# A change to a kernel

A Trainium2 kernel in raw Bass. Each change is traced through the code before it is run; then its result is given, and at the end why.

## The inputs

From the reference program:

~~~python
kernel_name = 'mk_flamingo_gated_d4_seqx_r8_0932b4'
~~~

The reference program's inputs, by name, type and shape:

~~~text
x: float32 [32, 56, 128]
ctx_1024: float32 [32, 1500, 128]
fside_1x16xSxS2_0: float32 [1, 16, 56, 1500]
mask_Bx1xSxS2_ik1: int32 [32, 1, 56, 1500]
mask_Bx1xSxS2_fk0: float32 [32, 1, 56, 1500]
g_xattn: float32 [4]
g_ffn: float32 [4]
L0_xattn_W_q: float32 [128, 128]
L0_xattn_b_q: float32 [128]
L0_xattn_W_k: float32 [128, 128]
L0_xattn_b_k: float32 [128]
L0_xattn_W_v: float32 [128, 128]
L0_xattn_b_v: float32 [128]
L0_xattn_W_o: float32 [128, 128]
L0_xattn_b_o: float32 [128]
L0_ffn_fast_b: float32 [16, 16]
L0_ffn_w_fc: float32 [512, 128]
L0_ffn_w_proj: float32 [128, 512]
L0_ffn_u: float32 [512, 16]
L0_ffn_v: float32 [16, 128]
L0_ffn_gate: float32 []
L1_xattn_w_q: float32 [128, 128]
L1_xattn_w_k: float32 [128, 128]
L1_xattn_w_v: float32 [128, 128]
L1_xattn_w_o: float32 [128, 128]
L1_ffn_gate_weight: float32 [8, 128]
L1_ffn_shared_gate_up: float32 [1876, 128]
L1_ffn_shared_down: float32 [128, 938]
L1_ffn_experts_gate_up: float32 [8, 1876, 128]
L1_ffn_experts_down: float32 [8, 128, 938]
L2_xattn_wq: float32 [128, 1024]
L2_xattn_wk: float32 [128, 1024]
L2_xattn_wv: float32 [128, 1024]
L2_xattn_wo: float32 [1024, 128]
L2_xattn_bo: float32 [128]
L2_xattn_w1: float32 [128, 512]
L2_xattn_b1: float32 [512]
L2_xattn_w2: float32 [512, 128]
L2_xattn_b2: float32 [128]
L2_xattn_ln1_g: float32 [128]
L2_xattn_ln1_b: float32 [128]
L2_xattn_ln2_g: float32 [128]
L2_xattn_ln2_b: float32 [128]
L2_ffn_router_w: float32 [8, 128]
L2_ffn_router_b: float32 [8]
L2_ffn_expert_weights: float32 [8, 128, 128]
L3_xattn_Wq: float32 [128, 128]
L3_xattn_bq: float32 [128]
L3_xattn_Wk: float32 [128, 128]
L3_xattn_bk: float32 [128]
L3_xattn_Wv: float32 [128, 128]
L3_xattn_bv: float32 [128]
L3_xattn_Wo: float32 [128, 128]
L3_xattn_bo: float32 [128]
L3_ffn_router_w: float32 [128, 8]
L3_ffn_router_b: float32 [8]
L3_ffn_expert_w: float32 [8, 128, 128]
L3_ffn_expert_b: float32 [8, 128]
~~~

## The kernel

This version passes the check below. Parts that the changes do not touch are left out, as marked.

~~~python
import itertools
import math
from contextlib import ExitStack
import numpy as np
import concourse.bass as bass
from concourse import mybir
F32 = mybir.dt.float32
I32 = mybir.dt.int32
BF16 = mybir.dt.bfloat16
ALU = mybir.AluOpType
ACT = mybir.ActivationFunctionType
AX = mybir.AxisListType
B, S, KEYS, D = 32, 56, 1500, 128
T = B * S
# ... lines 15 to 19 left out
HP = H // 2
CH, KC = 12, 125
THIRD = KEYS // 3
# ... lines 23 to 35 left out
def wait(eng, sem, count):
    if isinstance(count, int) and count <= 0:
        return
    eng.wait_ge(sem, count)
# ... lines 40 to 47 left out
def is_at(n, where):
    return isinstance(n, int) and n == where
# ... lines 50 to 89 left out
def norm(nc, g, name, gate=None, out=None, twice=None, only_y=None):
    r = scope(nc, name)
    with r.ctx:
# ... lines 93 to 98 left out
        py = r.ps("py", [128, NQ, 512])
# ... lines 100 to 104 left out
        with nc.Block() as block:
# ... lines 106 to 125 left out
            def _(dve):
                if gate is not None or only_y:
                    for q in range(NQ):
# ... lines 129 to 133 left out
                        dve.scalar_tensor_tensor(xq, py[0:PAIR, q, :], g.gates[:, gate:gate + 1], xq,
                                                 ALU.mult, ALU.add).then_inc(x_ready, 1)
# ... lines 136 to 138 left out
                for rd in range(rounds):
# ... lines 140 to 154 left out
                    for t in range(TILES):
                        dve.tensor_scalar(xn[:, t, :], src[:, t, :], mv[:, t, 0:1], rs[:, t:t + 1],
                                          ALU.subtract, ALU.mult).then_inc(xn_ready, 1)
# ... lines 158 to 187 left out
def turned_attention(nc, g, name, a, w, mode):
    r = scope(nc, name)
    add = mode == "add"
    with r.ctx:
# ... lines 192 to 215 left out
        (const_in, ones_ready, bias_ready, q_turned, q_ready, q_split, q_stored, q_in_even, q_in_odd, blocks_ready,
         ctx_in_even, ctx_in_odd, k_turned, high_ready, rest_ready, mid_ready, low_ready, k_stored, k_in_even, k_in_odd,
         v_turned, v_ready, mask_in_even, mask_in_odd, push_ready, scores_ready, logits_ready, neg_ready, dve_lowered, act_lowered,
         pt_ready, exp_ready, pv_ready, mixed_ready, sums_ready, inv_ready, attn_ready, y_ready, y_copied) = (
            r.sem(n) for n in (
                "const_in", "ones_ready", "bias_ready", "q_turned", "q_ready", "q_split", "q_stored", "q_in_even",
                "q_in_odd", "blocks_ready", "ctx_in_even", "ctx_in_odd", "k_turned", "high_ready", "rest_ready",
                "mid_ready", "low_ready", "k_stored", "k_in_even", "k_in_odd", "v_turned", "v_ready", "mask_in_even", "mask_in_odd",
                "push_ready", "scores_ready", "logits_ready", "neg_ready", "dve_lowered", "act_lowered", "pt_ready",
# ... lines 225 to 227 left out
        k_in, mask_in = (k_in_even, k_in_odd), (mask_in_even, mask_in_odd)
# ... lines 229 to 237 left out
        with nc.Block() as block:
            @block.sync
            def _(sp):
# ... lines 241 to 245 left out
                def load_mask(n):
                    wait(sp, logits_ready, (n - 1) * 2 * HP)
                    for i in range(2):
                        sp.dma_start(shift[i * S:(i + 1) * S, n % 2, :], w["mask"][n]).then_inc(mask_in[n % 2], 16)
# ... lines 250 to 254 left out
                def pack_keys(n):
# ... lines 256 to 259 left out
                    wait(sp, scores_ready, (n - 1) * 2 * HP)
                    if add and n > 1:
                        load_mask(n)
                    for i, part in enumerate(K_PART):
                        if n > 1:
                            sp.wait_ge(scores_ready, 2 * ((n - 1) * HP + i))
# ... lines 266 to 269 left out
                if add:
                    load_mask(0)
                    load_mask(1)
# ... lines 273 to 287 left out
            def _(pool):
# ... lines 289 to 296 left out
                pool.tensor_scalar(bq[:], bq[:], scale, None, ALU.mult).then_inc(bias_ready, 1)
                def push(n):
                    pool.wait_ge(mask_in[n % 2], (n // 2 + 1) * 32)
                    pool.tensor_scalar(shift[:, n % 2, :], shift[:, n % 2, :], -1000000.0, None,
                                       ALU.mult).then_inc(push_ready, 1)
                def blocks(n):
                    pool.wait_ge(q_in[n % 2], (n // 2 + 1) * NPART * 16)
                    wait(pool, scores_ready, (n - 1) * 2 * HP)
                    pool.tensor_tensor(q_blocks[:, n % 2, :, :, :],
                                       q_now[:, n % 2, :, :].unsqueeze(2).broadcast_to((PACKED, HP, 2, S)),
                                       row_head[:].unsqueeze(1).unsqueeze(3).broadcast_to((PACKED, HP, 2, S)),
                                       ALU.mult).then_inc(blocks_ready, 1)
                def split(n):
                    for i in range(3):
                        cols = slice(i * THIRD, (i + 1) * THIRD)
# ... lines 312 to 331 left out
            def _(pe):
# ... lines 333 to 336 left out
                def keys(n, i):
                    if i == 0:
                        pe.wait_ge(ctx_in[n % 2], (n // 2 + 1) * 16)
                        wait(pe, v_ready, 3 * n)
                        wait(pe, y_copied, n - 3)
                    wait(pe, rest_ready, 3 * n + i)
                    pe.matmul(side[:, 0:THIRD], wk[:], ctx_t[:, n % 2, i * THIRD:(i + 1) * THIRD],
                              start=True, stop=True).then_inc(k_turned, 1)
                def values(n, b):
                    pe.wait_ge(rest_ready, 3 * n + 3)
                    wait(pe, v_ready, 3 * n + b)
# ... lines 348 to 351 left out
                def sums(n):
                    pe.wait_ge(mixed_ready, n + 1)
                    pe.wait_ge(v_ready, 3 * min(n + 4, B))
# ... lines 355 to 362 left out
                def score(n, p, h):
# ... lines 364 to 373 left out
                    last.then_inc(scores_ready, 1)
# ... lines 375 to 386 left out
                def weigh(n, grp, chunks):
                    if chunks[0] == 0:
                        pe.wait_ge(exp_ready, 3 * (n * HP + 4 * grp + 4))
                        pe.wait_ge(v_ready, 3 * (n + 1))
# ... lines 391 to 440 left out
            def _(act):
# ... lines 442 to 446 left out
                def keep(n, i):
                    act.wait_ge(k_turned, 3 * n + i + 1)
                    wait(act, k_stored, 16 * n)
                    act.activation(k_parts[:, 0, i * THIRD:(i + 1) * THIRD], side[:, 0:THIRD], ACT.Identity,
# ... lines 451 to 501 left out
            def _(dve):
                def keep(n, i):
                    cols = slice(i * THIRD, (i + 1) * THIRD)
# ... lines 505 to 508 left out
                    dve.scalar_tensor_tensor(k_rest[:, cols], side[:, 0:THIRD], bk[:], k_parts[:, 0, cols],
# ... lines 510 to 519 left out
                def hold_values(n, b):
# ... lines 521 to 523 left out
                    dve.tensor_tensor(v_columns(n, b),
                                      side[0:KC, :].rearrange("p (c h e) -> p c h e", c=4, e=2 * DH),
                                      bv[0:KC, :].rearrange("p (h e) -> p h e", e=2 * DH).unsqueeze(1).broadcast_to(
                                          (KC, 4, HP, 2 * DH)), ALU.add).then_inc(v_ready, 1)
                def shifted(n, p, h):
                    at = n * HP + p
                    dve.wait_ge(scores_ready, 2 * at + h + 1)
# ... lines 531 to 540 left out
                def negate(n, p):
                    dve.wait_ge(logits_ready, 2 * (n * HP + p) + 2)
                    dve.tensor_scalar(neg_top[:, n % 2, p:p + 1], tops[:, n % 2, p, 0:1], tops[:, n % 2, p, 1:2], -1.0,
                                      ALU.max, ALU.mult).then_inc(neg_ready, 1)
# ... lines 545 to 551 left out
                def normalise(n):
                    dve.wait_ge(inv_ready, n + 1)
                    wait(dve, y_ready, n)
                    dve.tensor_tensor(attn[:], mixed[:], inv[:], ALU.mult).then_inc(attn_ready, 1)
# ... lines 556 to 584 left out
PV_RING = 6
KEY_RING = 12
def masked_attention(nc, g, name, a, w):
    r = scope(nc, name)
    with r.ctx:
# ... lines 590 to 601 left out
        probs_t = r.sb("probs_t", [128, PV_RING, CH, PAIR])
        k_parts = r.sb("k_parts", [D, 2, 3, THIRD], BF16)
        masked = r.sb("masked", [PAIR, 2, KEYS], BF16)
        mask_in = r.sb("mask_in", [PAIR, THIRD], I32)
        out_t = r.sb("out_t", [KC, CH, S])
        q_blocks = r.sb("q_blocks", [PACKED, 2, HP, 2, S], BF16)
        good = r.sb("good", [128, 2, 512], I32)
        clean_late = r.sb("clean_late", [128, THIRD])
        mixed = r.sb("mixed", [128, 2 * PAIR])
        out_sum = r.sb("out_sum", [128, PAIR])
        tops = r.sb("tops", [PAIR, 2, HP, 2])
        neg_top = r.sb("neg_top", [PAIR, 2, HP])
        share = r.sb("share", [PAIR, HP])
        counted, floor = r.sb("counted", [PAIR, 2]), r.sb("floor", [PAIR, 2])
        zero = r.sb("zero", [128, 1])
        x_rows = g.x[:].rearrange("p t d -> p (t d)")
        logits.append(x_rows[:, 0:KEYS])
        q_now = x_rows[0:PACKED, KEYS:KEYS + HP * S].bitcast(BF16).rearrange("p (j a s) -> p j a s", j=2, a=HP)
        raw_k = g.xn_t[:, 0:2 * THIRD].rearrange("p (j k) -> p j k", j=2)
        clean_k = (g.xn_t[:, 2 * THIRD:3 * THIRD], clean_late[:])
        attn = g.xn_t[:, 3 * THIRD:3 * THIRD + 2 * PAIR]
        below = g.y_t[:, 0:512]
        raw_v = g.y_t[0:KC, 512:1536].rearrange("p (j k) -> p j k", j=2)
        y_now = g.y_t[:, 1536:1536 + S]
        wq = clean_late[:, 0:D]
        early = probs_t[:].rearrange("p a c q -> p (a c q)")
        q_parts = early[:, 0:3 * T // 2].bitcast(BF16).rearrange("p (a t) -> p a t", a=3)
        q_good = early[:, 3 * T // 2:5 * T // 2].bitcast(I32)
        q_below, q_t = early[:, 5 * T // 2:7 * T // 2], early[:, 7 * T // 2:9 * T // 2]
        q_raw = g.y_t
        scores = [r.ps(f"scores{i}", [128, 2, 512]) for i in range(2)]
        pt = [r.ps(f"pt{i}", [128, 512]) for i in range(2)]
        po, side = r.ps("po", [128, 512]), r.ps("side", [128, 512])
# ... lines 635 to 641 stand in the diff
            r.sem(n) for n in (
                "x_away", "const_in", "bias_in", "ones_ready", "clean_steps", "q_turned", "q_ready", "q_guarded",
# ... lines 644 to 650 stand in the diff
        q_in, k_stored = (q_in_even, q_in_odd), (k_stored_even, k_stored_odd)
        ctx_in, k_in = (ctx_in0, ctx_in1, ctx_in2), (k_in0, k_in1, k_in2)
        scale = 1.0 / math.sqrt(DH)
        NPART = len(K_PART)
        Q_CLEAN = 5
        consts = [(wk[:], w["wk"]), (wv[:], w["wv"]), (wo[:], w["wo_tiles"]), (row_head[:], a["c_row_head"]),
                  (tile_sum[:], a["c_tile_sum"]), (wq, w["wq"]), (bq[:], w["bq"]), (bk[:], w["bk"]), (bo[:], w["bo"]),
                  (bv[:], w["bv"].partition_broadcast(128))]
        nconst = 16 * len(consts)
        def third(i):
            return slice(i * THIRD, (i + 1) * THIRD)
        def v_columns(n, b):
            return v[:, n % 3, 4 * b:4 * b + 4, 0:HP * V1].rearrange("p c (h e) -> p c h e", e=V1)[:, :, :, 1:V1]
        def as_v(t):
            return t.rearrange("p (c h e) -> p c h e", c=4, e=2 * DH)
        with nc.Block() as block:
            @block.sync
            def _(sp):
                for dst, src in consts:
                    sp.dma_start(dst, src).then_inc(const_in, 16)
                sp.dma_start(a["x_scratch"], g.x[:]).then_inc(x_away, 16)
                def load_ctx(n, i):
                    wait(sp, v_turned, 3 * (n - 1) + i + 1)
                    sp.dma_start(ctx_t[:, third(i)], a["ctx_t"][n][:, third(i)]).then_inc(ctx_in[i], 16)
                def load_mask(n, i):
                    wait(sp, masked_ready, 3 * n + i)
                    for h in range(2):
                        sp.dma_start(mask_in[h * S:(h + 1) * S, :], w["mask"][n][:, third(i)]).then_inc(mask_loaded, 16)
                def load_mask_t(n):
                    wait(sp, out_ready, n)
                    sp.dma_start(out_t[:].bitcast(I32), w["mask_t"][n]).then_inc(mask_t_in, 16)
                def load_queries(n):
                    wait(sp, blocks_ready, n - 1)
# ... lines 684 to 686 left out
                def store_keys(n, i):
                    at = 3 * n + i
                    sp.wait_ge(low_ready, at + 1)
                    sp.dma_start(a["k_scratch"][n % 2].rearrange("a f k -> f a k")[:, :, third(i)],
                                 k_parts[:, at % 2, :, :]).then_inc(k_stored[at % 2], 16)
                def load_keys(n, h, some):
                    at = 2 * n + h
                    if some[0] == 0 and h == 0:
                        for j in range(2):
                            done = 3 * n + 2 - j
                            sp.wait_ge(k_stored[done % 2], 16 * (done // 2 + 1))
                    for i in some:
                        wait(sp, scores_ready, 8 * (at - 2) + i)
                        sp.dma_start(k_packed[16 * i:16 * i + 16, 4 * (at % 3):4 * (at % 3) + 4, :],
                                     a["k_scratch"][n % 2][K_PART[i]].rearrange("(p r) k -> r p k", r=16)[
                                         :, 4 * h:4 * h + 4, :]).then_inc(k_in[at % 3], 16)
                for i in range(3):
                    load_ctx(0, i)
                load_mask(0, 0)
                sp.dma_start(bias[:], a["bias"]).then_inc(bias_in, 16)
                for i in range(3):
                    store_keys(0, i)
                for i in range(3):
                    load_ctx(1, i)
                load_keys(0, 0, range(NPART))
                load_mask(0, 1)
                sp.wait_ge(q_split, 4)
                sp.wait_ge(x_away, 16)
                sp.dma_start(a["q_scratch"].rearrange("a f t -> f a t"), q_parts).then_inc(q_stored, 16)
                load_mask(0, 2)
                sp.wait_ge(q_stored, 16)
                load_queries(0)
                load_queries(1)
                load_keys(0, 1, range(NPART))
                for i in range(3):
                    store_keys(1, i)
                    load_ctx(2, i)
                load_mask(1, 0)
                for n in range(B):
                    if n + 1 < B:
                        load_keys(n + 1, 0, (0, 1))
                        load_mask(n + 1, 1)
                        load_keys(n + 1, 0, (2, 3))
                    load_mask_t(n)
                    if n + 1 < B:
                        load_mask(n + 1, 2)
                        load_keys(n + 1, 0, (4, 5))
                    if n + 2 < B:
                        load_mask(n + 2, 0)
                    if n > 1:
                        sp.wait_ge(y_copied, n - 1)
                        sp.dma_start(a["y_scratch"][:, (n - 2) * S:(n - 1) * S], y_now).then_inc(y_stored, 16)
                    for i in range(3):
                        if n + 1 < B:
                            load_keys(n + 1, 1, (2 * i, 2 * i + 1))
                        if n + 2 < B:
                            store_keys(n + 2, i)
                        if n + 3 < B:
                            load_ctx(n + 3, i)
                    if n + 2 < B:
                        load_queries(n + 2)
                for n in (B - 2, B - 1):
                    sp.wait_ge(y_copied, n + 1)
                    sp.dma_start(a["y_scratch"][:, n * S:(n + 1) * S], y_now).then_inc(y_stored, 16)
                sp.wait_ge(y_stored, 16 * B)
                sp.wait_ge(pt_ready, B * HP * 3)
                sp.wait_ge(blocks_ready, B)
                sp.dma_start(g.x[:], a["x_scratch"]).then_inc(x_away, 16)
                sp.dma_start(g.y_t[:], a["y_scratch"]).then_inc(x_away, 16)
                sp.wait_ge(x_away, 48)
            @block.gpsimd
            def _(pool):
                pool.memset(v[:], 1.0)
                pool.memset(zero[:], 0.0)
# ... lines 761 to 775 stand in the diff
                    pool.tensor_tensor(q_blocks[:, n % 2, :, :, :],
                                       q_now[:, n % 2, :, :].unsqueeze(2).broadcast_to((PACKED, HP, 2, S)),
# ... lines 778 to 807 stand in the diff
                    pool.wait_ge(rest_ready, at + 1)
                    pool.tensor_copy(k_parts[:, at % 2, 1, :], clean_k[at % 2]).then_inc(mid_ready, 1)
                    pool.wait_ge(mid_ready, at + 1)
                    pool.tensor_tensor(k_parts[:, at % 2, 2, :], clean_k[at % 2], k_parts[:, at % 2, 1, :],
                                       ALU.subtract).then_inc(low_ready, 1)
                def tidy(n):
                    guard(n, 0)
                    guard(n, 1)
                    split(n, 0)
                    guard(n, 2)
                    split(n, 1)
                    guard(n, 3)
# ... lines 820 to 848 stand in the diff
                        blocks(n + 1)
                    if n + 2 < B:
                        guard(n + 2, 4)
                        guard(n + 2, 5)
            @block.tensor
            def _(pe):
                pe.wait_ge(const_in, nconst)
                for q in range(NQ):
                    pe.matmul(scores[q // 2][:, q % 2, 0:QUAD], wq, g.xn_t[:, q * QUAD:(q + 1) * QUAD],
                              start=True, stop=True).then_inc(q_turned, 1)
                def keys(n, i):
                    pe.wait_ge(ctx_in[i], 16 * (n + 1))
                    if i == 0:
                        wait(pe, raw_v_ready, 3 * n)
                        wait(pe, y_copied, n - 3)
                    wait(pe, raw_k_ready, 3 * n + i)
                    pe.matmul(side[:, 0:THIRD], wk[:], ctx_t[:, third(i)], start=True, stop=True).then_inc(k_turned, 1)
                def values(n, b):
                    pe.wait_ge(raw_k_ready, 3 * n + 3)
                    wait(pe, raw_v_ready, 3 * n + b)
                    for c in range(4 * b, 4 * b + 4):
                        last = pe.matmul(side[0:KC, (c % 4) * D:(c % 4 + 1) * D], ctx_t[:, c * KC:(c + 1) * KC], wv[:],
                                         start=True, stop=True)
                    last.then_inc(v_turned, 1)
                def widen(n):
                    pe.wait_ge(po_read, n + 1)
                    pe.wait_ge(share_ready, n + 1)
                    for p in range(HP):
                        last = pe.matmul(po[32 * (p % 4):32 * (p % 4) + 32, (p // 4) * PAIR:(p // 4 + 1) * PAIR],
                                         share[:, p:p + 1].broadcast_to((PAIR, 32)), g.ident[0:PAIR, 0:PAIR],
                                         start=True, stop=True)
                    last.then_inc(share_wide, 1)
                def sums(n):
                    pe.wait_ge(mixed_ready, n + 1)
                    pe.wait_ge(raw_v_ready, 3 * min(n + 4, B))
# ... lines 884 to 891 left out
                def score(n, p, h):
# ... lines 893 to 896 left out
                    if p == 0 and h == 0:
                        pe.wait_ge(blocks_ready, n + 1)
                        pe.wait_ge(counted_ready, n + 1)
                    wait(pe, logits_ready, 2 * at + h - 1)
                    for b in range(2):
# ... lines 902 to 904 left out
                        last = pe.matmul(scores[h][0:PAIR, b, 0:QTR], pusher[:], masked[:, n % 2, cols],
                                         start=False, stop=True)
                    last.then_inc(scores_ready, 1)
# ... lines 908 to 916 left out
                def weigh(n, grp, chunks):
                    if chunks[0] == 0:
                        pe.wait_ge(exp_ready, 3 * (n * HP + 4 * grp + 4))
                        pe.wait_ge(v_ready, 3 * (n + 1))
# ... lines 921 to 931 left out
                def weigh_masked(n, grp):
                    if grp == 0:
                        pe.wait_ge(out_t_ready, n + 1)
                    for c in range(CH):
                        for j in range(4):
                            p = 4 * grp + j
                            last = pe.matmul(po[32 * j:32 * j + 32, 2 * PAIR + grp * S:2 * PAIR + (grp + 1) * S],
                                             v[:, n % 3, c, V1 * p:V1 * p + 32], out_t[:, c, :],
# ... lines 940 to 989 left out
            def _(act):
# ... lines 991 to 995 left out
                def keep(n, i):
# ... lines 997 to 1000 left out
                    wait(act, k_ready, at - 1)
                    act.activation(raw_k[:, at % 2, :], side[:, 0:THIRD], ACT.Identity, bias=bk[:]).then_inc(raw_k_ready, 1)
# ... lines 1003 to 1007 left out
                def exp(n, p, t):
# ... lines 1009 to 1011 left out
                    if t == 0:
                        done = at - PV_RING
                        if done >= 0:
                            act.wait_ge(pv_ready, done // 4 + 1)
# ... lines 1016 to 1019 left out
                def count(n):
                    act.wait_ge(masked_ready, 3 * n + 3)
                    act.activation(masked[:, n % 2, :], masked[:, n % 2, :], ACT.Copy,
                                   accum_out=counted[:, n % 2:n % 2 + 1]).then_inc(counted_ready, 1)
# ... lines 1024 to 1066 left out
                weigh_share(B - 1)
                mix(B - 1)
                finish(B - 1)
            @block.vector
            def _(dve):
                def clean_queries():
                    limit = -MASKED * scale
                    dve.wait_ge(q_ready, NQ)
                    dve.tensor_scalar(q_good, q_raw[:], 0.0, 0.0, ALU.mult, ALU.is_equal).then_inc(q_guarded, 1)
                    dve.tensor_scalar(q_below, q_raw[:], 0.0, -limit, ALU.min, ALU.max).then_inc(q_guarded, 1)
                    dve.tensor_scalar(q_t, q_raw[:], 0.0, limit, ALU.max, ALU.min).then_inc(q_guarded, 1)
                    dve.wait_ge(q_guarded, 3)
                    dve.tensor_tensor(q_t, q_t, q_below, ALU.add).then_inc(q_guarded, 1)
                    dve.wait_ge(q_guarded, 4)
                    dve.copy_predicated(q_t, q_good, q_raw[:]).then_inc(q_guarded, 1)
                    dve.wait_ge(q_guarded, Q_CLEAN)
                    dve.tensor_copy(q_parts[:, 0, :], q_t).then_inc(q_split, 1)
                    dve.wait_ge(q_split, 1)
                    dve.tensor_tensor(q_t, q_t, q_parts[:, 0, :], ALU.subtract).then_inc(q_split, 1)
                    dve.wait_ge(q_split, 2)
                    dve.tensor_copy(q_parts[:, 1, :], q_t).then_inc(q_split, 1)
                    dve.wait_ge(q_split, 3)
                    dve.tensor_tensor(q_parts[:, 2, :], q_t, q_parts[:, 1, :], ALU.subtract).then_inc(q_split, 1)
                def clean_bias():
                    is_nan, zeros = logits[0].bitcast(I32), logits[1]
                    dve.wait_ge(bias_in, 16)
                    dve.memset(zeros, 0.0).then_inc(clean_steps, 1)
                    dve.wait_ge(clean_steps, 1)
                    for p in range(HP):
                        at = bias[:, p, :]
                        dve.tensor_tensor(is_nan, at, at, ALU.not_equal).then_inc(clean_steps, 1)
                        dve.wait_ge(clean_steps, 3 * p + 2)
                        dve.copy_predicated(at, is_nan, zeros).then_inc(clean_steps, 1)
# ... lines 1100 to 1108 stand in the diff
                    if at > 1:
                        dve.wait_ge(k_stored[at % 2], 16 * (at // 2))
                    dve.tensor_copy(k_parts[:, at % 2, 0, :], clean_k[at % 2]).then_inc(high_ready, 1)
                    dve.wait_ge(high_ready, at + 1)
                    dve.tensor_tensor(clean_k[at % 2], clean_k[at % 2], k_parts[:, at % 2, 0, :],
                                      ALU.subtract).then_inc(rest_ready, 1)
                def keep_values(n, b):
                    dve.wait_ge(v_turned, 3 * n + b + 1)
                    if n == 0:
                        dve.wait_ge(q_guarded, Q_CLEAN)
                    wait(dve, v_ready, 3 * n + b - 1)
                    dve.tensor_tensor(as_v(raw_v[:, (3 * n + b + 3) % 2, :]), as_v(side[0:KC, :]),
                                      bv[0:KC, :].rearrange("p (h e) -> p h e", e=2 * DH).unsqueeze(1).broadcast_to(
# ... lines 1122 to 1127 stand in the diff
                    if i < 3:
                        take_keys(n, i)
                    else:
                        take_values(n, i - 3)
                def floors(n):
                    at = floor[:, n % 2:n % 2 + 1]
                    dve.wait_ge(counted_ready, n + 1)
                    dve.tensor_scalar(at, counted[:, n % 2:n % 2 + 1], 0.5, LOW, ALU.is_lt, ALU.mult).then_inc(floor_steps, 1)
                    dve.wait_ge(floor_steps, 2 * n + 1)
                    dve.tensor_scalar(at, at, MASKED, None, ALU.add).then_inc(floor_steps, 1)
                def shifted(n, p, h):
                    at = n * HP + p
                    dve.wait_ge(scores_ready, 2 * at + h + 1)
                    if h == 0:
                        wait(dve, pt_ready, 3 * (at - 2))
                        if p == 0:
                            dve.wait_ge(floor_steps, 2 * n + 2)
                    cols = slice(h * HALF, (h + 1) * HALF)
                    dve.tensor_tensor_reduce(
                        out=logits[at % 3][:, cols].rearrange("p (b k) -> p b k", b=2), in0=scores[h][0:PAIR, :, 0:QTR],
                        in1=bias[:, p, cols].rearrange("p (b k) -> p b k", b=2),
                        scale=1.0, scalar=floor[:, n % 2:n % 2 + 1], op0=ALU.add, op1=ALU.max,
                        accum_out=tops[:, n % 2, p, h:h + 1]).then_inc(logits_ready, 1)
                def negate(n, p):
                    dve.wait_ge(logits_ready, 2 * (n * HP + p) + 2)
                    dve.tensor_scalar(neg_top[:, n % 2, p:p + 1], tops[:, n % 2, p, 0:1], tops[:, n % 2, p, 1:2], -1.0,
                                      ALU.max, ALU.mult).then_inc(neg_ready, 1)
                def share_of(n):
                    dve.wait_ge(neg_ready, (n + 1) * HP)
                    wait(dve, share_wide, n)
                    dve.tensor_scalar(share[:], neg_top[:, n % 2, :], MASKED, 0.0, ALU.add, ALU.min).then_inc(share_arg, 1)
                def add_masked(n):
                    dve.wait_ge(share_wide, n + 1)
                    wait(dve, y_ready, n)
                    wide = po[:, 0:2 * PAIR].rearrange("p (g i s) -> p g i s", g=2, i=2)
                    dve.tensor_tensor(attn.rearrange("p (g i s) -> p g i s", g=2, i=2), wide,
                                      out_sum[:].rearrange("p (g s) -> p g s", g=2).unsqueeze(2).broadcast_to(
                                          (128, 2, 2, S)), ALU.mult).then_inc(share_used, 1)
                    dve.wait_ge(share_used, n + 1)
                    dve.tensor_tensor(mixed[:], mixed[:], attn, ALU.add).then_inc(mixed_ready, 1)
                def normalise(n):
                    dve.wait_ge(sums_ready, n + 1)
                    dve.reciprocal(attn, side[:, 0:2 * PAIR]).then_inc(attn_steps, 1)
                    dve.wait_ge(attn_steps, 3 * n + 1)
                    dve.tensor_tensor(attn, mixed[:], attn, ALU.mult).then_inc(attn_steps, 1)
                    dve.wait_ge(attn_steps, 3 * n + 2)
                    dve.tensor_tensor(mixed[:].bitcast(I32), attn, attn, ALU.not_equal).then_inc(attn_steps, 1)
                    dve.wait_ge(attn_steps, 3 * n + 3)
                    dve.copy_predicated(attn, mixed[:].bitcast(I32),
                                        zero[:].broadcast_to((128, 2 * PAIR))).then_inc(attn_ready, 1)
                dve.wait_ge(ones_ready, 2)
# ... lines 1179 to 1191 stand in the diff
                    for p in range(HP):
# ... lines 1193 to 1198 stand in the diff
                        if p == 0 and n > 0:
                            share_of(n - 1)
                        if p == 5 and n > 0:
                            add_masked(n - 1)
                        if p == 6 and n > 0:
                            normalise(n - 1)
                        if p == 7 and n + 1 < B:
                            floors(n + 1)
                        negate(n, p)
                share_of(B - 1)
                add_masked(B - 1)
                normalise(B - 1)
def hidden_layer(nc, r, block, src, up, down, chunks, rows, act_fn, put, psum, extra=None):
    up_ready, raw_free, h_ready, down_ready, y_used = (
        r.sem(n) for n in ("up_ready", "raw_free", "h_ready", "down_ready", "y_used"))
    h = r.sb("h", [rows, 2, QUAD])
    pu = [psum("pu0", [128, 512]), psum("pu1", [128, 512])]
    py = [psum("py0", [128, 512]), psum("py1", [128, 512])]
    items = [(q, k) for q in range(NQ) for k in range(chunks)]
    @block.tensor
    def _(pe):
        def add_down(i):
            q, k = items[i]
            pe.wait_ge(h_ready, i + 1)
            if k == 0:
                wait(pe, y_used, q - 1)
            pe.matmul(py[q % 2][:, 0:QUAD], down(k), h[:, i % 2, :], start=(k == 0),
                      stop=(k == chunks - 1)).then_inc(down_ready, 1)
        if extra is not None:
            extra["tensor"](pe)
        for i, (q, k) in enumerate(items):
            wait(pe, h_ready, i - 1)
            last = pe.matmul(pu[i % 2][0:rows, 0:QUAD], up(k), src[:, q * QUAD:(q + 1) * QUAD],
# ... lines 1232 to 1253 left out
def ternary(dve, chain, w, r, name, rows, cols):
    scale, half, neg = (r.sb(f"{name}_{n}", [128, rows]) for n in ("scale", "half", "neg"))
    below, tern = r.sb(f"{name}_below", [128, cols]), r.sb(f"{name}_tern", [128, cols])
    chain(dve.tensor_reduce(scale[:], w[:], AX.X, ALU.add, apply_absolute_value=True))
    chain(dve.tensor_scalar(scale[:], scale[:], 1.0 / cols, 1e-5, ALU.mult, ALU.max))
    chain(dve.tensor_scalar(half[:], scale[:], 0.5, None, ALU.mult))
    chain(dve.tensor_scalar(neg[:], scale[:], -0.5, None, ALU.mult))
    for i in range(rows):
        wi = w[:, i, :]
        chain(dve.tensor_scalar(below[:], wi, neg[:, i:i + 1], None, ALU.is_lt))
        chain(dve.scalar_tensor_tensor(tern[:], wi, half[:, i:i + 1], below[:], ALU.is_gt, ALU.subtract))
        chain(dve.tensor_tensor(tern[:], tern[:], wi, ALU.subtract))
        chain(dve.tensor_tensor(wi, wi, tern[:], ALU.add))
        chain(dve.tensor_scalar(wi, wi, scale[:, i:i + 1], None, ALU.mult))
def ffn0(nc, g, a):
    r = scope(nc, "ffn0")
    FC, RANK = 4, 16
    with r.ctx:
# ... lines 1272 to 1275 left out
        low, mid = r.sb("low", [RANK, T]), r.sb("mid", [RANK, T])
# ... lines 1277 to 1285 left out
        def tensor(pe):
# ... lines 1287 to 1298 left out
            for q in range(NQ):
# ... lines 1300 to 1302 left out
                pe.matmul(pl[q % 2][0:RANK, 0:QUAD], b_t[:], low[:, cols], start=True,
# ... lines 1304 to 1306 left out
        def scalar(act):
# ... lines 1308 to 1311 left out
            for q in range(NQ):
                act.wait_ge(low_ready, q + 1)
                act.activation(low[:, q * QUAD:(q + 1) * QUAD], pl[q % 2][0:RANK, 0:QUAD],
# ... lines 1315 to 1343 left out
def route(nc, g, name, a, w_router, b_router, weigh, cw, cwb, cw_t=None):
    r = scope(nc, name)
    with r.ctx:
# ... lines 1347 to 1356 left out
        with nc.Block() as block:
# ... lines 1358 to 1402 left out
            def _(dve):
# ... lines 1404 to 1415 left out
                do(dve.tensor_tensor(p[:], p[:], wide(s1), ALU.mult))
                def best(m, hot):
                    do(dve.tensor_reduce(m[:], p[:], AX.X, ALU.max))
                    do(dve.tensor_tensor(t1[:], p[:], wide(m), ALU.not_equal))
                    do(dve.scalar_tensor_tensor(t1[:], t1[:], 100.0,
                                                order[:].unsqueeze(1).broadcast_to(tuple(shape)),
                                                ALU.mult, ALU.add))
                    do(dve.tensor_reduce(s2[:], t1[:], AX.X, ALU.min))
                    do(dve.tensor_tensor(hot[:], wide(s2),
                                         order[:].unsqueeze(1).broadcast_to(tuple(shape)), ALU.is_equal))
                best(m1, hot1)
                if weigh == "top1":
                    dve.tensor_tensor(cw[:], hot1[:], wide(m1), ALU.mult).then_inc(cw_ready, 1)
                else:
                    do(dve.scalar_tensor_tensor(p[:], hot1[:], -2.0, p[:], ALU.mult, ALU.add))
# ... lines 1431 to 1435 left out
                    do(dve.tensor_tensor(m1[:], m1[:], s1[:], ALU.mult))
                    do(dve.tensor_tensor(m2[:], m2[:], s1[:], ALU.mult))
                    if weigh == "top2_L2":
# ... lines 1439 to 1441 left out
                        do(dve.tensor_scalar(s2[:], s2[:], eps, 1.0, ALU.mult, ALU.add))
                        do(dve.tensor_tensor(s1[:], s1[:], s2[:], ALU.mult))
                        do(dve.tensor_tensor(m1[:], m1[:], s1[:], ALU.mult))
                        do(dve.tensor_tensor(m2[:], m2[:], s1[:], ALU.mult))
                    do(dve.tensor_tensor(hot1[:], hot1[:], wide(m1), ALU.mult))
                    do(dve.tensor_tensor(hot2[:], hot2[:], wide(m2), ALU.mult))
# ... lines 1448 to 1452 left out
def experts(nc, g, name, a, w_experts, cwb, b_experts=None, cw_t=None):
    r = scope(nc, name)
    with r.ctx:
# ... lines 1456 to 1458 left out
        py = [r.ps(f"py{q}", [128, 512]) for q in range(NQ)]
        loaded, xs_ready, xs_used, y_ready, y_copied = (
            r.sem(n) for n in ("loaded", "xs_ready", "xs_used", "y_ready", "y_copied"))
        with nc.Block() as block:
# ... lines 1463 to 1468 left out
            def _(dve):
                for e in range(E):
                    wait(dve, xs_used, e - 1)
                    dve.tensor_tensor(xs[:, e % 2, :], g.xn_t[:], cwb[:, e, :], ALU.mult).then_inc(xs_ready, 1)
# ... lines 1473 to 1501 left out
def ffn1(nc, g, a):
    r = scope(nc, "ffn1")
    with r.ctx:
# ... lines 1505 to 1510 left out
        pg, pu, py = ([r.ps(f"{n}{i}", [128, 512]) for i in range(2)] for n in ("pg", "pu", "py"))
# ... lines 1512 to 1525 left out
        with nc.Block() as block:
# ... lines 1527 to 1581 left out
            def _(dve):
                def take(n, q):
                    wait(dve, sum_ready, n * NQ + q - 1)
                    cols = cwb[:, n, q * QUAD:(q + 1) * QUAD] if isinstance(n, int) else \
                        cwb[:].rearrange("p e t -> p (e t)")[:, bass.ds(n * T + q * QUAD, QUAD)]
                    dve.tensor_tensor(part[:, q % 2, :], py[q % 2][:, 0:QUAD], cols, ALU.mult).then_inc(part_ready, 1)
                def body(n, j, half):
                    for i, (q, k) in enumerate(items):
                        dve.wait_ge(silu_ready, n * N + i + 1)
                        wait(dve, down_ready, n * N + i - 1)
                        dve.tensor_tensor(h[0:size(k), i % 2, :], silu[0:size(k), i % 2, :],
                                          pu[i % 2][0:size(k), 0:QUAD], ALU.mult).then_inc(h_ready, 1)
                        if k == 0 and not (is_at(n, 0) and q == 0):
                            dve.wait_ge(down_ready, n * N + i)
                            take(n if q else n - 1, (q - 1) % NQ)
# ... lines 1597 to 1601 left out
                take(E, NQ - 1)
def attention2(nc, g, a):
    whole = scope(nc, "attn2")
    INNER, HW = H2 * DH2, 512
    with whole.ctx:
# ... lines 1607 to 1611 left out
        with r.ctx:
# ... lines 1613 to 1621 left out
            with nc.Block() as block:
# ... lines 1623 to 1677 left out
                def _(dve):
# ... lines 1679 to 1683 left out
                    for t in range(TILES):
# ... lines 1685 to 1693 left out
                        dve.tensor_tensor(qn[:, t % 2, :].rearrange("p (h d) -> p h d", h=H2),
                                          pq[t % 2][0:PAIR, :, :].rearrange("p a (h d) -> p (a h) d", h=8),
                                          rn[:, t % 2, :].unsqueeze(2).broadcast_to((PAIR, H2, DH2)),
                                          ALU.mult).then_inc(qn_ready, 1)
                    copy(TILES - 1)
        r = scope(nc, "attn2k")
        with r.ctx:
# ... lines 1701 to 1714 left out
            (held, const_in, ctx_even, ctx_odd, steps, var_ready, root_ctx, scale_ready, raw_ready, scaled, cn_ready, c_turned, c_copied, k_ready,
             sq_ready, ss_ready, root_ready, clipped, kn_ready, summed, gram_low, gram_high, state_ready, state_copied,
             q_copied, y_ready, y_copied) = (r.sem(n) for n in (
                 "held", "const_in", "ctx_even", "ctx_odd", "steps", "var_ready", "root_ctx", "scale_ready", "raw_ready", "scaled", "cn_ready", "c_turned",
                 "c_copied", "k_ready", "sq_ready", "ss_ready", "root_ready", "clipped", "kn_ready", "summed", "gram_low",
# ... lines 1720 to 1722 left out
            with nc.Block() as block:
# ... lines 1724 to 1732 left out
                def _(pool):
                    pool.wait_ge(const_in, 32)
                    def body(n, j, half):
                        pool.wait_ge(raw_ready, (n + 1) * CH)
                        pool.tensor_tensor(cn[:, j, :, :], cn[:, j, :, :],
                                           gain[:].unsqueeze(1).broadcast_to((KC, CH, D)), ALU.mult).then_inc(scaled, 1)
# ... lines 1739 to 1746 left out
                def _(pe):
# ... lines 1748 to 1753 left out
                    def keys(n, c):
# ... lines 1755 to 1760 left out
                        last.then_inc(k_ready, 1)
# ... lines 1762 to 1812 left out
                def _(act):
# ... lines 1814 to 1816 left out
                    def turned(n, c):
                        i = n * CH + c
                        act.wait_ge(c_turned, i + 1)
                        wait(act, k_ready, i - 1)
# ... lines 1821 to 1846 left out
                    def body(n, j, half):
                        for c in range(CH):
                            i = n * CH + c
                            act.wait_ge(k_ready, i + 1)
# ... lines 1851 to 1869 left out
                def _(dve):
# ... lines 1871 to 1888 left out
                    def scales(n):
# ... lines 1890 to 1893 left out
                        dve.scalar_tensor_tensor(off[:], mv[:, :, 0], -1.0, rs[:], ALU.mult, ALU.mult).then_inc(scale_ready, 1)
# ... lines 1895 to 1897 left out
                    def body(n, j, half):
                        nj, nhalf = 1 - j, (half if j == 0 else half + 1)
                        for c in range(CH):
# ... lines 1901 to 1915 left out
                            dve.tensor_tensor(kn[:, c % 2, :].rearrange("p (h d) -> p h d", h=H2),
                                              pk[c % 2][0:KC, :, :].rearrange("p a (h d) -> p (a h) d", h=8),
                                              rn[:, c % 2, :].unsqueeze(2).broadcast_to((KC, H2, DH2)),
                                              ALU.mult).then_inc(kn_ready, 1)
# ... lines 1920 to 1961 left out
        at, row = 32 * j + 1 + DH * i, (4 * grp + j) * 2 * DH + DH * i
# ... lines 1963 to 2070 left out
~~~

## The check

Each version is built for the chip and then run in the instruction-level simulator with its race detector on. The run must end, and the outputs must be finite and agree with the reference within bounds. A version can fail by a data race, a semaphore race, a deadlock, NaN or inf, wrong values, a read of memory that it has not written, or a refusal by the build. The simulator fills memory that was never written with NaN and refuses most reads of bytes that still belong to an earlier tile.

## Change 1, to the kernel above

~~~diff
--- before.py
+++ after.py
@@ -635,7 +635,7 @@
         (x_away, const_in, bias_in, ones_ready, clean_steps, q_turned, q_ready, q_guarded, q_split, q_stored, q_in_even,
          q_in_odd, blocks_ready, ctx_in0, ctx_in1, ctx_in2, k_turned, raw_k_ready, rough_steps, rough_ready, k_ready,
          high_ready, rest_ready, mid_ready, low_ready, k_stored_even, k_stored_odd, k_in0, k_in1, k_in2, v_turned,
-         raw_v_ready, v_ready, mask_loaded, masked_ready, counted_ready, floor_steps, mask_t_in, out_t_ready,
+         raw_v_ready, v_ready, good_ready, mask_loaded, masked_ready, counted_ready, floor_steps, mask_t_in, out_t_ready,
          scores_ready, logits_ready, neg_ready, lowered, pt_ready, exp_ready, pv_ready, out_ready, po_read,
          share_arg, share_ready, share_wide, share_used, mixed_ready, sums_ready, attn_steps, attn_ready, y_ready,
          y_copied, y_stored) = (
@@ -644,7 +644,7 @@
                 "q_split", "q_stored", "q_in_even", "q_in_odd", "blocks_ready", "ctx_in0", "ctx_in1", "ctx_in2",
                 "k_turned", "raw_k_ready", "rough_steps", "rough_ready", "k_ready", "high_ready", "rest_ready",
                 "mid_ready", "low_ready", "k_stored_even", "k_stored_odd", "k_in0", "k_in1", "k_in2", "v_turned",
-                "raw_v_ready", "v_ready", "mask_loaded", "masked_ready", "counted_ready", "floor_steps", "mask_t_in",
+                "raw_v_ready", "v_ready", "good_ready", "mask_loaded", "masked_ready", "counted_ready", "floor_steps", "mask_t_in",
                 "out_t_ready", "scores_ready", "logits_ready", "neg_ready", "lowered", "pt_ready", "exp_ready",
                 "pv_ready", "out_ready", "po_read", "share_arg", "share_ready", "share_wide", "share_used",
                 "mixed_ready", "sums_ready", "attn_steps", "attn_ready", "y_ready", "y_copied", "y_stored"))
@@ -761,15 +761,6 @@
                 pool.tensor_scalar(pusher[:], g.ident[0:PAIR, 0:PAIR], -BIG, None, ALU.mult).then_inc(ones_ready, 1)
                 pool.wait_ge(const_in, nconst)
                 pool.tensor_scalar(bq[:], bq[:], scale, None, ALU.mult).then_inc(ones_ready, 1)
-                def mark(n, i):
-                    pool.wait_ge(mask_loaded, 32 * (3 * n + i + 1))
-                    if n > 1:
-                        pool.wait_ge(scores_ready, 2 * HP * (n - 1))
-                    pool.tensor_scalar(masked[:, n % 2, third(i)], mask_in[:], 0.0, None,
-                                       ALU.is_equal).then_inc(masked_ready, 1)
-                def mark_t(n):
-                    pool.wait_ge(mask_t_in, 16 * (n + 1))
-                    pool.tensor_scalar(out_t[:], out_t[:].bitcast(I32), 0.0, None, ALU.is_equal).then_inc(out_t_ready, 1)
                 def blocks(n):
                     pool.wait_ge(q_in[n % 2], (n // 2 + 1) * NPART * 16)
                     wait(pool, scores_ready, (n - 1) * 2 * HP)
@@ -778,30 +769,25 @@
                                        row_head[:].unsqueeze(1).unsqueeze(3).broadcast_to((PACKED, HP, 2, S)),
                                        ALU.mult).then_inc(blocks_ready, 1)
                 def guard(n, i):
-                    at, done = 6 * n + i, 4 * (6 * n + i)
+                    done = 3 * (6 * n + i)
                     if i < 3:
                         pool.wait_ge(raw_k_ready, 3 * n + i + 1)
                         wait(pool, low_ready, 3 * n + i - 1)
                         raw, to = raw_k[:, (3 * n + i) % 2, :], clean_k[(3 * n + i) % 2]
-                        where, low = good[:, at % 2, 0:THIRD], below[:, 0:THIRD]
+                        low = below[:, 0:THIRD]
                     else:
                         pool.wait_ge(raw_v_ready, 3 * n + i - 2)
                         wait(pool, pv_ready, 2 * (n - 2))
                         wait(pool, out_ready, n - 2)
                         raw, to = as_v(raw_v[:, (3 * n + i) % 2, :]), v_columns(n, i - 3)
-                        where, low = as_v(good[0:KC, at % 2, :]), as_v(below[0:KC, :])
-                    if i in (2, 3, 4):
-                        pool.wait_ge(k_ready, 3 * n + i - 1)
-                    else:
-                        wait(pool, v_ready, 3 * n + {0: -1, 1: 0, 5: 1}[i])
-                    if at == 0:
+                        low = as_v(below[0:KC, :])
+                    if n == 0 and i == 0:
                         pool.wait_ge(q_guarded, Q_CLEAN)
-                    pool.tensor_scalar(where, raw, 0.0, 0.0, ALU.mult, ALU.is_equal).then_inc(rough_steps, 1)
                     pool.tensor_scalar(low, raw, 0.0, MASKED, ALU.min, ALU.max).then_inc(rough_steps, 1)
                     pool.tensor_scalar(to, raw, 0.0, -MASKED, ALU.max, ALU.min).then_inc(rough_steps, 1)
+                    pool.wait_ge(rough_steps, done + 2)
+                    pool.tensor_tensor(to, to, low, ALU.add).then_inc(rough_steps, 1)
                     pool.wait_ge(rough_steps, done + 3)
-                    pool.tensor_tensor(to, to, low, ALU.add).then_inc(rough_steps, 1)
-                    pool.wait_ge(rough_steps, done + 4)
                     pool.sem_inc(rough_ready, 1)
                 def split(n, i):
                     at = 3 * n + i
@@ -820,29 +806,16 @@
                     split(n, 2)
                     guard(n, 4)
                     guard(n, 5)
-                mark(0, 0)
                 tidy(0)
-                mark(0, 1)
-                mark(0, 2)
                 blocks(0)
                 tidy(1)
                 for n in range(B):
-                    if n + 1 < B:
-                        mark(n + 1, 0)
                     if n + 2 < B:
                         guard(n + 2, 0)
-                    if n + 1 < B:
-                        mark(n + 1, 1)
-                    if n + 2 < B:
                         guard(n + 2, 1)
                         split(n + 2, 0)
-                    if n + 1 < B:
-                        mark(n + 1, 2)
-                    if n + 2 < B:
                         guard(n + 2, 2)
                         split(n + 2, 1)
-                    mark_t(n)
-                    if n + 2 < B:
                         guard(n + 2, 3)
                         split(n + 2, 2)
                     if n + 1 < B:
@@ -1100,9 +1073,30 @@
                         dve.wait_ge(clean_steps, 3 * p + 3)
                         dve.tensor_scalar(at, at, -MASKED, MASKED, ALU.min, ALU.max).then_inc(clean_steps, 1)
                         dve.wait_ge(clean_steps, 3 * p + 4)
+                def mark(n, i):
+                    dve.wait_ge(mask_loaded, 32 * (3 * n + i + 1))
+                    if n > 1:
+                        dve.wait_ge(scores_ready, 2 * HP * (n - 1))
+                    dve.tensor_scalar(masked[:, n % 2, third(i)], mask_in[:], 0.0, None,
+                                      ALU.is_equal).then_inc(masked_ready, 1)
+                def mark_t(n):
+                    dve.wait_ge(mask_t_in, 16 * (n + 1))
+                    dve.tensor_scalar(out_t[:], out_t[:].bitcast(I32), 0.0, None, ALU.is_equal).then_inc(out_t_ready, 1)
+                def finite(n, i):
+                    at = 6 * n + i
+                    if i < 3:
+                        dve.wait_ge(raw_k_ready, 3 * n + i + 1)
+                        wait(dve, v_ready if i < 2 else k_ready, 3 * n + (i - 1, i - 1, 1)[i])
+                        raw, where = raw_k[:, (3 * n + i) % 2, :], good[:, at % 2, 0:THIRD]
+                    else:
+                        dve.wait_ge(raw_v_ready, 3 * n + i - 2)
+                        dve.wait_ge(k_ready if i < 5 else v_ready, 3 * n + (i - 1 if i < 5 else 1))
+                        raw, where = raw_v[:, (3 * n + i) % 2, :], good[0:KC, at % 2, :]
+                    dve.tensor_scalar(where, raw, 0.0, 0.0, ALU.mult, ALU.is_equal).then_inc(good_ready, 1)
                 def take_keys(n, i):
                     at = 3 * n + i
                     dve.wait_ge(rough_ready, 6 * n + i + 1)
+                    dve.wait_ge(good_ready, 6 * n + i + 1)
                     dve.copy_predicated(clean_k[at % 2], good[:, (6 * n + i) % 2, 0:THIRD],
                                         raw_k[:, at % 2, :]).then_inc(k_ready, 1)
                     dve.wait_ge(k_ready, at + 1)
@@ -1122,6 +1116,7 @@
                                           (KC, 4, HP, 2 * DH)), ALU.add).then_inc(raw_v_ready, 1)
                 def take_values(n, b):
                     dve.wait_ge(rough_ready, 6 * n + b + 4)
+                    dve.wait_ge(good_ready, 6 * n + b + 4)
                     dve.copy_predicated(v_columns(n, b), as_v(good[0:KC, (6 * n + b + 3) % 2, :]),
                                         as_v(raw_v[:, (3 * n + b + 3) % 2, :])).then_inc(v_ready, 1)
                 def take(n, i):
@@ -1179,13 +1174,15 @@
                 clean_queries()
                 for n in (0, 1):
                     for i in range(3):
+                        finite(n, i)
                         take(n, i)
                     for b in range(3):
                         keep_values(n, b)
-                        if b > 0:
-                            take(n, b + 2)
-                    take(n, 5)
+                        finite(n, b + 3)
+                        take(n, b + 3)
                     if n == 0:
+                        for i in range(3):
+                            mark(0, i)
                         clean_bias()
                         floors(0)
                 for n in range(B):
@@ -1193,6 +1190,12 @@
                         shifted(n, p, 0)
                         if p > 1 and n + 2 < B:
                             take(n + 2, p - 2)
+                        if 0 < p < 7 and n + 2 < B:
+                            finite(n + 2, p - 1)
+                        if p in (0, 2, 4) and n + 1 < B:
+                            mark(n + 1, p // 2)
+                        if p == 5:
+                            mark_t(n)
                         shifted(n, p, 1)
                         if 3 <= p < 6 and n + 2 < B:
                             keep_values(n + 2, p - 3)
~~~

### Trace

1. The diff, in order.
 - The semaphore tuple and its name string each gain `good_ready`, in the same place, after `v_ready`.
 - Pool loses `mark` (`mask_in` to `masked`, `masked_ready`) and `mark_t` (`out_t`, `out_t_ready`).
 - Pool `guard` loses the `good` write and the `k_ready`/`v_ready` waits. `rough_steps` goes from 4 to 3 per guard.
 - The Pool schedule loses its mark calls.
 - DVE gains `mark`, `mark_t` and `finite` (`raw_k`/`raw_v` to `good`, `good_ready`).
 - `take_keys` and `take_values` gain a `good_ready` wait.
 - The DVE prologue is reordered around the new calls, and the main loop gains them.

2. `rough_steps`. Guard number g = 6n+i has `done = 3*g`. Guard 0 issues two steps, waits 2, adds, waits 3, then raises `rough_ready`. Guard 1 starts at 3 and waits 5 and 6. The last, g=191, has done=573 and waits 575 and 576. The single `below` buffer is rewritten only after the previous guard's add has been waited for. The count closes.

3. Do the waits removed from `guard` protect anything besides `good`? The writes to `clean_k[(3n+i)%2]` keep `wait(pool, low_ready, 3 * n + i - 1)`, the low split of the tenant two back, which follows that tenant's `rest_ready` and `k_ready`. The writes to `v_columns` keep `pv_ready` and `out_ready`; the PE readers of that slot wait on `v_ready` (`weigh`), so the old DVE write is covered transitively. `raw_k` and `raw_v` have their own ready waits. Pool no longer touches `good`.

4. `good` has two slots, at%2. A `finite` must follow the take two numbers earlier.
 - i=0: take (n-1,4) gives v_ready 3n-1; the wait is 3n-1.
 - i=1: take (n-1,5) gives 3n; the wait is 3n.
 - i=2: take (n,0) gives k_ready 3n+1; the wait is 3n+1.
 - i=3 and i=4: k_ready 3n+2 and 3n+3, matching i-1.
 - i=5: take (n,3) gives v_ready 3n+1, as waited.
 
 Every reuse is waited for.

5. Are writer and reader of `good` in the right order on DVE? In the loop, p=1 runs finite 0; p=2 runs take 0 then finite 1; p=6 runs take 4 then finite 5; p=7 runs take 5. Each take waits `good_ready` 6N+i+1, and finite numbers rise without a gap, starting from 12 after the prologue. The Trainium skill warns that DVE program order does not make a same-engine read-after-write safe; here the semaphore covers it. There is one incrementing engine, so no different increment can meet the wait.

6. Raw sources. `finite` i>=3 reads `raw_v[(3n+i)%2]`; `keep_values` b writes `(3n+b+3)%2`, the same slot, and raises `raw_v_ready` to 3n+b+1 = 3n+i-2, the value waited for. In the loop, keep_values 0, 1, 2 run at p=3, 4, 5 and finite 3, 4, 5 at p=4, 5, 6. Overwriting waits for v_ready 3n+b-1, the take two back, which itself waited for `good_ready` and `rough_ready`. ACT `keep` waits for `k_ready` at-1, likewise after the old finite.

7. Shapes and legality. Keys are [128,500] in and out; values are [125,512], and the flat layout equals the `as_v` view used later. The operands are SBUF fp32 to I32 with the same pair of ops as `q_good` in `clean_queries`, on the same engine. `mark` reads I32 and writes bf16 in SBUF. `mark_t` is in place at the same addresses and 4-byte width. No PSUM or space is added.

8. `masked`, `mask_in` and `out_t`. The DMA for mask(n,i) waits masked_ready 3n+i, after the previous mark read the buffer; that mark waited the full 32 increments. `mark` n>1 waits scores_ready 16(n-1), and the scores of n-2 waited `counted_ready`, so ACT's in-place write and PE's reads are closed. `load_mask_t` waits out_ready n before overwriting `out_t`. Mark order is (0,0..2), (1,0), (1,1)..., matching the counts.

9. Prologue deadlock? For n=0 DVE runs finite and take 0..2. Keep 2 needs k_ready 1, which take 0 gives. Then keep_values 0, finite 3, take 3; guard 3 needs split 1, hence rest_ready from take 1. All are earlier on DVE. Values b=1 waits raw_v_ready 1, met. Then mark(0,1) needs SP past store_keys(0), load_ctx(1) (v_turned 3) and load_keys(0,0), all supplied. mark(0,2) needs q_split 4 and the q store, supplied by `clean_queries`. Pool's `blocks(0)` follows tidy(0), independent of DVE's later work. For n=1 the SP loads of ctx 1 already precede load_mask(0,1).

10. Main loop deadlock through SP? At n=0, mark(1,0) at p=0 uses the load issued before the loop. SP's load_mask(1,1) follows load_keys with scores_ready 1, available; mark(1,1) at p=2. Load_keys (2,3) needs scores_ready 3, met at p=1; then load_mask_t(0), load_mask(1,2), so mark(1,2) at p=4 and mark_t at p=5 are fed. For n=10, load_mask_t(10) waits out_ready 10. The old Pool ran mark(n+1,2) before guard(n+2,2), whose result DVE needed at p=4; that dependence sits at the same DVE point now. mark_t preceded guard 3, needed at p=5, likewise. mark(n+1,1) moves from gating p=3 to p=2; SP's iteration n-1 tail needs low_ready and v_turned from earlier DVE work, so it can arrive. At n=31 only mark_t remains.

11. Does `finite(n+2,0)` at p=1 wait too early? It needs raw_k_ready 3(n+2)+1, from PE `keys` and ACT `keep`. Previously DVE first needed that at p=2. PE may go on to score(n,2,0) while DVE is held, since that needs logits 16n+3. `keys` waits raw_v_ready 3(n+2), from an earlier iteration, and y_copied n-1, of an earlier batch, and `keep` waits k_ready 3(n+2)-1, already met. The slots of `keys` and `keep` in the PE and ACT loops are left out, so a cycle there can be neither shown nor excluded. The printed pace (values kept from p=3, after all three keys) fits keys at p=0..2.

12. Similarly, mark_t at p=5 feeds `weigh_masked(n,0)`, whose PE place is left out; guard's out_ready n wait in iteration n fits its issue after iteration n's scores.

13. Forecast: no race, miscount or illegal operand appears. The riskiest new access is the DVE write of `good` in `finite`, closed by its `k_ready`/`v_ready` wait. The residual doubt is a hang from the earlier raw_k_ready wait at p=1. A pass is the expectation.

Verdict before the run: it passes the check (chance of passing: 71 in 100).

### Result

The version deadlocked.

~~~text
DeadlockException: Deadlock detected!
simulate(): machine quiescent with 41 timeline(s) still parked — deadlock:
  core 0 I-18909: parked on SemWait { wait: SyncWait { sync_type: semaphore, id: 142, ant_name: Some("attn0_neg_ready"), wait_mode: sem_ge_imm, wait_value: Some(5), wait_reg: None }, receive_overhead_ns: 8 }
  core 0 I-2244: parked on SemWait { wait: SyncWait { sync_type: semaphore, id: 122, ant_name: Some("attn0_rest_ready"), wait_mode: sem_ge_imm, wait_value: Some(9), wait_reg: None }, receive_overhead_ns: 35 }
[cut]
~~~

## Trying a fix

`rest_ready` 9 is Pool's `split(2, 2)`, at=8, waiting for DVE `take_keys(2, 2)`. `neg_ready` 5 is short of `negate(0, 4)`; its waiter is likely ACT's `lower`. Both place DVE in n=0, no later than p=4. There `take(2, 2)` waits `k_stored_even` 64, whose fourth store is `store_keys(2, 0)` (at=6). On SP, `load_mask(2, 0)` precedes that store and waits `masked_ready` 6, raised by `mark(1, 2)`. The change put this mark at p=4 behind the take: a cycle. Pool formerly marked before `guard(2, 2)`, whose `rough_ready` this take awaits. The repair here puts `mark(n + 1, 2)` ahead of `take(n + 2, 2)`. Moving the mark branch above the take keeps every mark at its p; `mark_t` feeds no such store and stays.

~~~diff
--- before.py
+++ after.py
@@ -1189,10 +1189,10 @@
                     for p in range(HP):
                         shifted(n, p, 0)
+                        if p in (0, 2, 4) and n + 1 < B:
+                            mark(n + 1, p // 2)
                         if p > 1 and n + 2 < B:
                             take(n + 2, p - 2)
                         if 0 < p < 7 and n + 2 < B:
                             finite(n + 2, p - 1)
-                        if p in (0, 2, 4) and n + 1 < B:
-                            mark(n + 1, p // 2)
                         if p == 5:
                             mark_t(n)
~~~

SP can now pass `load_mask(n + 2, 0)`, and its `load_keys` wait of 16n+9 is met by the score that `shifted(n, 4, 0)` consumed. The mark needs `out_ready` n through `load_mask_t(n)`, as the old Pool order did before the same take. No count or space changes. What remains is a later hang through left-out PE slots, above all `weigh_masked` behind `mark_t` at p=5, and the last two batches, where old marks did not hold DVE. Chance of passing: 82 in 100.

The patched version passed the check.

The pass bears out the cycle, and the printed waits show that, with `load_mask(n + 2, 0)` ahead of `store_keys(n + 2, 0)` on SP, the mark at p=4 has to precede the take there; the patched version was not run on a chip. It cures the cycle. At p=2 the mark moves too, which this cycle did not require, and a take there now waits behind a mask load. Moving the p=4 mark alone would be narrower. The forecast's "old marks did not hold DVE" is too strong: at n=30 `floors(31)` waits `counted_ready`, which follows them.

## Why change 1 failed

The rule comes from the code: an engine cannot pass a wait whose increment stands behind another wait that depends on a later instruction of that same engine. Before the change the mark stood on Pool's queue, ahead of the guard, so it did not depend on the vector engine's take. A chip would hang too (not run): the Trainium skill's page on debugging hangs names unsatisfiable semaphore waits as a cause.

The trace in hindsight. Step 10 went wrong. It said "that dependence sits at the same DVE point now" and called `mark(1,2)` "fed". Feeding the mark was not the whole question: its increment also releases a mask load, and everything later on the sync queue. Within p=4 the take preceded the mark.

The printed `dve.wait_ge(k_stored[at % 2], 16 * (at // 2))` was visited by no step. Step 8 quoted the load's wait on 3n+i but used it only against races.

Steps 11 and 13 put the remaining doubt on the `raw_k_ready` wait at p=1. The message shows the vector engine past that in the first iteration, and the patched version passes with that wait at the same p.

Step 9's "independent of DVE's later work" is too broad: the queries that `blocks(0)` waits for are loaded behind `load_mask(0, 2)`, which waits for `mark(0, 1)` on the vector engine. That wait is met, so it does no harm.

To carry over. When an increment moves to another engine's queue, follow what it releases: list the waiting instruction and every later one on its in-order queue, and check that none is needed, directly or through another engine, by a wait standing before the increment's new place.
